# A change to a kernel

A Trainium2 kernel in Tile. Each change is traced through the code before it is run; then its result is given, and at the end why.

## The inputs

From the reference program:

~~~python
kernel_name = 'mk_cond_resid_d1_seqx_r4_8c6c49'
_drawn_inputs = setup_inputs
def setup_inputs(seed: int=0):
    np.random.seed(seed)
    _w = jnp.asarray
    def _rec_inputs():
        import jax
        import jax.numpy as jnp
        _rk = jax.random.key(seed)
        x = -0.0002928 + 1 * jax.random.normal(jax.random.fold_in(_rk, 1), (64, 64, 256), jnp.float32)
        _lenS = 64 - jax.random.randint(jax.random.fold_in(_rk, 7), (64,), 0, max(1, 64 // 4) + 1, jnp.int32)
        _lenS2 = 64 - jax.random.randint(jax.random.fold_in(_rk, 8), (64,), 0, max(1, 64 // 4) + 1, jnp.int32)
        cond_256 = -0.106481 + 1.03144 * jax.random.normal(jax.random.fold_in(_rk, 11), (64, 64), jnp.float32)
        return (x, cond_256)
    x, cond_256 = _rec_inputs()
    def _L0_cond_setup():
        import jax, jax.numpy as jnp
        import numpy as np
        TOP_K = 2
        EPS = 1e-06
        B, S, H, G, E, M = (2, 512, 256, 64, 8, 512)
        key = jax.random.key(seed)
        ks = jax.random.split(key, 16)
        s_h = 1.0 / np.sqrt(H)
        s_g = 1.0 / np.sqrt(G)
        s_m = 1.0 / np.sqrt(M)
        return {'x': jax.random.normal(ks[0], (B, S, H), jnp.float32), 'genre_embed': jax.random.normal(ks[1], (B, 1, G), jnp.float32), 'rms_w': jnp.ones((H,), jnp.float32), 'wg_W': jax.random.normal(ks[2], (H, E), jnp.float32) * s_h, 'wg_b': jnp.zeros((E,), jnp.float32), 'gg_W': jax.random.normal(ks[3], (G, E), jnp.float32) * s_g, 'gg_b': jnp.zeros((E,), jnp.float32), 'W1': jax.random.normal(ks[4], (E, H, M), jnp.float32) * s_h, 'b1': jnp.zeros((E, M), jnp.float32), 'W2': jax.random.normal(ks[5], (E, M, M), jnp.float32) * s_m, 'b2': jnp.zeros((E, M), jnp.float32), 'W3': jax.random.normal(ks[6], (E, M, H), jnp.float32) * s_m, 'b3': jnp.zeros((E, H), jnp.float32)}
    _L0_cond_all = _L0_cond_setup()
    _L0_cond_in = {k: v for k, v in _L0_cond_all.items() if k in ('rms_w', 'wg_W', 'wg_b', 'gg_W', 'gg_b', 'W1', 'b1', 'W2', 'b2', 'W3', 'b3')}
    del _L0_cond_all
    return {'x': x, 'cond_256': cond_256, 'L0_cond_rms_w': _L0_cond_in['rms_w'], 'L0_cond_wg_W': _L0_cond_in['wg_W'], 'L0_cond_wg_b': _L0_cond_in['wg_b'], 'L0_cond_gg_W': _L0_cond_in['gg_W'], 'L0_cond_gg_b': _L0_cond_in['gg_b'], 'L0_cond_W1': _L0_cond_in['W1'], 'L0_cond_b1': _L0_cond_in['b1'], 'L0_cond_W2': _L0_cond_in['W2'], 'L0_cond_b2': _L0_cond_in['b2'], 'L0_cond_W3': _L0_cond_in['W3'], 'L0_cond_b3': _L0_cond_in['b3']}
def setup_inputs(seed=0):
    import zlib
    import numpy as np
    out = dict(_drawn_inputs(seed))
    spreads = {'L0_cond_rms_w': (1.0, 0.2),
     'L0_cond_wg_b': (0.0, 0.1),
     'L0_cond_gg_b': (0.0, 0.1),
     'L0_cond_b1': (0.0, 0.32),
     'L0_cond_b2': (0.0, 0.1),
     'L0_cond_b3': (0.0, 0.1)}
    factors = {}
    for name, (base, spread) in spreads.items():
        noise = np.random.default_rng([zlib.crc32(name.encode()), seed]).standard_normal(out[name].shape)
        drawn = base * np.exp(spread * noise) if base else spread * noise
        out[name] = jnp.asarray(drawn.astype(out[name].dtype))
    for name, factor in factors.items():
        out[name] = (out[name] * factor).astype(out[name].dtype)
    return out
~~~

## The kernel

This version passes the check below.

~~~python
from contextlib import ExitStack
import concourse.bass as bass
import concourse.tile as tile
from concourse import mybir
from concourse.bass import ts
from concourse.masks import make_identity
from concourse._compat import with_exitstack
F32 = mybir.dt.float32
I32 = mybir.dt.int32
AF = mybir.ActivationFunctionType
ALU = mybir.AluOpType
AX = mybir.AxisListType
EPS = 1e-6
BIG = 3.0e38
@with_exitstack
def kernel_body(
    ctx: ExitStack,
    tc: tile.TileContext,
    x: bass.AP,
    cond: bass.AP,
    rms_w: bass.AP,
    wg_W: bass.AP,
    wg_b: bass.AP,
    gg_W: bass.AP,
    gg_b: bass.AP,
    W1: bass.AP,
    b1: bass.AP,
    W2: bass.AP,
    b2: bass.AP,
    W3: bass.AP,
    b3: bass.AP,
    out: bass.AP,
):
    nc = tc.nc
    P = 128
    B, S, H = x.shape
    G = cond.shape[1]
    E, _, M = W1.shape
    NT = B * S
    NI = NT // P
    TPB = 4
    NG = NI // TPB
    HC = H // P
    MC = M // P
    REP = P // B
    TOPK = 2
    BT = 128
    HB = BT // P
    NBLK = NT * TOPK // BT + E - 1
    NTILE = NBLK * HB
    xrows = x.rearrange("b s h -> (b s) h")
    orows = out.rearrange("b s h -> (b s) h")
    acc = tc.dram_tile([NT + BT, H], F32, name="acc")
    xr = xrows.rearrange("(p i) h -> p i h", p=P)
    const = ctx.enter_context(tc.tile_pool(name="const", bufs=1))
    wall = ctx.enter_context(tc.tile_pool(name="wall", bufs=1))
    vecs = const.tile([E * MC * 2 + HC, P], F32, name="vecs")
    nc.scalar.dma_start(vecs[0 : E * MC, :], b1.rearrange("e (c p) -> (e c) p", p=P))
    nc.scalar.dma_start(vecs[E * MC : 2 * E * MC, :], b2.rearrange("e (c p) -> (e c) p", p=P))
    nc.scalar.dma_start(vecs[2 * E * MC : 2 * E * MC + HC, :], rms_w.rearrange("(c p) -> c p", p=P))
    wg_in = const.tile([P, HC, E], F32, name="wg_in")
    nc.scalar.dma_start(wg_in, wg_W.rearrange("(c p) e -> p c e", p=P))
    cond_sb = const.tile([B, G], F32, name="cond_sb")
    nc.scalar.dma_start(cond_sb, cond)
    gg_sb = const.tile([G + 2, E], F32, name="gg_sb")
    nc.scalar.dma_start(gg_sb[0:G, :], gg_W)
    nc.scalar.dma_start(gg_sb[G : G + 1, :], gg_b.unsqueeze(0))
    nc.scalar.dma_start(gg_sb[G + 1 : G + 2, :], wg_b.unsqueeze(0))
    b3_sb = const.tile([P, E, H], F32, name="b3_sb")
    w1a = wall.tile([P, E, HC, M], F32, name="w1a")
    w2a = wall.tile([P, E, MC, M], F32, name="w2a")
    w3a = wall.tile([P, E, MC, H], F32, name="w3a")
    ident = const.tile([P, P], F32, name="ident")
    make_identity(nc, ident)
    rank = const.tile([P, E], F32, name="rank")
    nc.gpsimd.iota(rank, [[-1, E]], base=E, channel_multiplier=0, allow_small_or_imprecise_dtypes=True)
    iot = const.tile([P, P], F32, name="iot")
    nc.gpsimd.iota(iot, [[1, P]], base=0, channel_multiplier=0, allow_small_or_imprecise_dtypes=True)
    tok = const.tile([P, NI], F32, name="tok")
    nc.gpsimd.iota(tok, [[1, NI]], base=1, channel_multiplier=NI, allow_small_or_imprecise_dtypes=True)
    sparerow = const.tile([P, NBLK, HB], F32, name="sparerow")
    nc.gpsimd.iota(
        sparerow, [[0, NBLK], [P, HB]], base=NT + 1, channel_multiplier=1, allow_small_or_imprecise_dtypes=True
    )
    ones = const.tile([P, P], F32, name="ones")
    nc.gpsimd.memset(ones, 1.0)
    tri = const.tile([P, P], F32, name="tri")
    nc.gpsimd.affine_select(
        out=tri, in_=ones, pattern=[[1, P]], compare_op=ALU.is_gt, fill=0.0, base=0, channel_multiplier=-1
    )
    seg = const.tile([P, E, NI], F32, name="seg")
    nc.gpsimd.memset(seg, 1.0)
    nc.gpsimd.memset(seg[:, :, 0:1], 0.0)
    idx = const.tile([P, NTILE], I32, name="idx")
    cwt = const.tile([P, NTILE], F32, name="cwt")
    ebt = const.tile([P, NBLK], I32, name="ebt")
    vT = const.tile([P, 2, E, MC], F32, name="vT")
    with (
        tc.tile_pool(name="gx", bufs=1) as gx,
        tc.tile_pool(name="gw", bufs=3) as gw,
        tc.tile_pool(name="ps_t", bufs=2, space=bass.MemoryType.PSUM) as ps_t,
        tc.tile_pool(name="ps_g", bufs=1, space=bass.MemoryType.PSUM) as ps_g,
        tc.tile_pool(name="ps_s", bufs=2, space=bass.MemoryType.PSUM) as ps_s,
    ):
        xin = []
        for j in range(NG):
            xt = gx.tile([P, TPB, H], F32, tag="xin", bufs=5, name=f"x{j}")
            nc.sync.dma_start(xt, xr[:, ts(j, TPB), :])
            xin.append(xt)
        def load_weights(e):
            nc.sync.dma_start(w1a[:, e], W1[e].rearrange("(c p) m -> p c m", p=P))
            nc.sync.dma_start(w2a[:, e], W2[e].rearrange("(c p) n -> p c n", p=P))
            nc.sync.dma_start(w3a[:, e], W3[e].rearrange("(c p) h -> p c h", p=P))
        load_weights(0)
        nc.sync.dma_start(b3_sb, b3.unsqueeze(0).to_broadcast([P, E, H]))
        load_weights(1)
        nc.sync.dma_start(acc[0:NT, :], xrows)
        for h in range(HB):
            nc.sync.dma_start(acc[NT + h * P : NT + (h + 1) * P, :], b3_sb[:, h, :])
        for e in range(2, E):
            load_weights(e)
        nv = 2 * E * MC + HC
        vps = ps_s.tile([P, nv], F32, tag="small", name="vps")
        nc.tensor.transpose(vps, vecs, ident[:nv, :nv])
        nc.vector.tensor_copy(vT.rearrange("p l e c -> p (l e c)"), vps[:, 0 : 2 * E * MC])
        rwT = gx.tile([P, HC], F32, name="rwT")
        nc.vector.tensor_copy(rwT, vps[:, 2 * E * MC : nv])
        wg_sb = gx.tile([P, HC, 32], F32, name="wg_sb")
        nc.vector.memset(wg_sb, 0.0)
        for c in range(HC):
            nc.vector.tensor_scalar(wg_sb[:, c, 0:E], wg_in[:, c, :], rwT[:, c : c + 1], None, ALU.mult)
        cps = ps_s.tile([G, B], F32, tag="small", name="cps")
        nc.tensor.transpose(cps, cond_sb, ident[:B, :B])
        condT = gx.tile([G + 2, B, REP], F32, name="condT")
        nc.vector.memset(condT[G : G + 2, :, :], 1.0)
        for r in range(REP):
            nc.vector.tensor_copy(condT[0:G, :, r], cps)
        gps = ps_s.tile([P, E], F32, tag="small", name="gps")
        nc.tensor.matmul(gps, lhsT=condT.rearrange("g b r -> g (b r)"), rhs=gg_sb, start=True, stop=True)
        ggate = gx.tile([P, E], F32, name="ggate")
        nc.vector.tensor_copy(ggate, gps)
        ss = gx.tile([P, NI], F32, name="ss")
        graw = gx.tile([P, NI, E], F32, name="graw")
        gT_ps = None
        for j in range(NG):
            xTj = gw.tile([P, HC, TPB * P], F32, tag="xTj", name=f"xTj{j}")
            for c in range(HC):
                tp = ps_t.tile([P, TPB * P], F32, tag="tp", name=f"tp{j}_{c}")
                for k in range(TPB):
                    nc.tensor.transpose(tp[:, ts(k, P)], xin[j][:, k, ts(c, P)], ident)
                nc.vector.tensor_copy(xTj[:, c, :], tp)
            for k in range(TPB):
                i = j * TPB + k
                sq = gw.tile([P, H], F32, tag="sq", name=f"sq{i}")
                nc.scalar.activation(sq, xin[j][:, k, :], AF.Square, accum_out=ss[:, i : i + 1])
            q = j % 4
            if q == 0:
                gT_ps = ps_g.tile([P, TPB * P], F32, tag="gT", name=f"gT{j}")
            for c in range(HC):
                nc.tensor.matmul(
                    gT_ps[32 * q : 32 * q + 32, :],
                    lhsT=wg_sb[:, c, :],
                    rhs=xTj[:, c, :],
                    start=(c == 0),
                    stop=(c == HC - 1),
                )
            if q == 3:
                gT = gx.tile([P, TPB * P], F32, tag="gTs", name=f"gTs{j}")
                nc.vector.tensor_copy(gT, gT_ps)
                gtp = ps_g.tile([P, TPB, 4, 32], F32, tag="gtp", name=f"gtp{j}")
                for k in range(TPB):
                    nc.tensor.transpose(gtp[:, k].rearrange("p q e -> p (q e)"), gT[:, ts(k, P)], ident)
                h = j // 4
                nc.vector.tensor_copy(
                    graw[:, ts(h, 16), :].rearrange("p (q k) e -> p q k e", q=4),
                    gtp[:, :, :, 0:E].rearrange("p k q e -> p q k e"),
                )
        def t2(name):
            return gx.tile([P, NI], F32, name=name)
        def t3(name):
            return gx.tile([P, NI, E], F32, name=name)
        def te(name, dt=F32):
            return gx.tile([P, E], dt, name=name)
        def over_e(t):
            return t.unsqueeze(2).to_broadcast([P, NI, E])
        def over_i(t):
            return t.unsqueeze(1).to_broadcast([P, NI, E])
        V = nc.vector
        var = t2("var")
        V.tensor_scalar(var, ss, 1.0 / H, EPS, ALU.mult, ALU.add)
        root = t2("root")
        nc.scalar.activation(root, var, AF.Sqrt)
        y = t2("y")
        V.reciprocal(y, root)
        t = t2("t")
        V.tensor_tensor(t, var, y, ALU.mult)
        V.tensor_tensor(t, t, y, ALU.mult)
        V.tensor_scalar(t, t, -0.5, 1.5, ALU.mult, ALU.add)
        rstd = t2("rstd")
        V.tensor_tensor(rstd, y, t, ALU.mult)
        gate = t3("gate")
        V.tensor_tensor(gate, graw, over_e(rstd), ALU.mult)
        V.tensor_tensor(gate, gate, over_i(ggate), ALU.add)
        m1 = t2("m1")
        V.tensor_reduce(m1, gate, AX.X, ALU.max)
        w = t3("w")
        V.tensor_tensor(w, gate, over_e(m1), ALU.subtract)
        nc.scalar.activation(w, w, AF.Exp)
        den = t2("den")
        V.tensor_reduce(den, w, AX.X, ALU.add)
        V.reciprocal(den, den)
        V.tensor_tensor(w, w, over_e(den), ALU.mult)
        def pick(g, m, name):
            sc = t3(f"sc{name}")
            V.tensor_tensor(sc, g, over_e(m), ALU.is_equal)
            V.tensor_tensor(sc, sc, over_i(rank), ALU.mult)
            top = t2(f"top{name}")
            V.tensor_reduce(top, sc, AX.X, ALU.max)
            V.tensor_tensor(sc, sc, over_e(top), ALU.is_equal)
            return sc
        oh1 = pick(gate, m1, "1")
        V.scalar_tensor_tensor(gate, oh1, -BIG, gate, ALU.mult, ALU.add)
        m2 = t2("m2")
        V.tensor_reduce(m2, gate, AX.X, ALU.max)
        oh2 = pick(gate, m2, "2")
        mask = gx.tile([P, E, NI], F32, name="mask")
        maskv = mask.rearrange("p e i -> p i e")
        V.tensor_tensor(maskv, oh1, oh2, ALU.add)
        inc = gx.tile([P, E, NI], F32, name="inc")
        V.tensor_tensor_scan(
            inc.rearrange("p e i -> p (e i)"),
            seg.rearrange("p e i -> p (e i)"),
            mask.rearrange("p e i -> p (e i)"),
            0.0,
            ALU.mult,
            ALU.add,
        )
        cnt = te("cnt")
        V.tensor_copy(cnt, inc[:, :, NI - 1])
        offp = ps_s.tile([P, 2, E], F32, tag="small", name="offp")
        nc.tensor.matmul(offp[:, 0, :], lhsT=tri, rhs=cnt, start=True, stop=True)
        nc.tensor.matmul(offp[:, 1, :], lhsT=ones, rhs=cnt, start=True, stop=True)
        nb_i = te("nb_i", I32)
        V.tensor_scalar(nb_i, offp[:, 1, :], 1.0, float(BT - 1), ALU.max, ALU.add)
        V.tensor_scalar(nb_i, nb_i, BT.bit_length() - 1, None, ALU.arith_shift_right)
        nb = te("nb")
        V.tensor_copy(nb, nb_i)
        endb = te("endb")
        V.tensor_tensor_scan(endb, ones[:, 0:E], nb, 0.0, ALU.mult, ALU.add)
        base = te("base")
        V.tensor_tensor(base, endb, nb, ALU.subtract)
        V.tensor_scalar(base, base, float(BT), -1.0, ALU.mult, ALU.add)
        V.tensor_tensor(base, base, offp[:, 0, :], ALU.add)
        slot = t3("slot")
        V.tensor_tensor(slot, inc.rearrange("p e i -> p i e"), over_i(base), ALU.add)
        eb_f = gx.tile([P, NBLK], F32, name="eb_f")
        ebc = gx.tile([P, NBLK, E - 1], F32, name="ebc")
        nc.vector.tensor_tensor(
            ebc,
            iot[:, 0:NBLK].unsqueeze(2).to_broadcast([P, NBLK, E - 1]),
            endb[:, 0 : E - 1].unsqueeze(1).to_broadcast([P, NBLK, E - 1]),
            ALU.is_ge,
        )
        V.tensor_reduce(eb_f, ebc, AX.X, ALU.add)
        V.tensor_copy(ebt, eb_f)
        tmp = t3("tmp")
        los, his, cws = [], [], []
        for k, oh in enumerate((oh1, oh2)):
            sl = t2(f"sl{k}")
            V.tensor_tensor(tmp, slot, oh, ALU.mult)
            V.tensor_reduce(sl, tmp, AX.X, ALU.add)
            ck = t2(f"ck{k}")
            V.tensor_tensor(tmp, w, oh, ALU.mult)
            V.tensor_reduce(ck, tmp, AX.X, ALU.add)
            sli = gx.tile([P, NI], I32, name=f"sli{k}")
            V.tensor_copy(sli, sl)
            loi = gx.tile([P, NI], I32, name=f"loi{k}")
            V.tensor_scalar(loi, sli, P - 1, None, ALU.bitwise_and)
            hii = gx.tile([P, NI], I32, name=f"hii{k}")
            V.tensor_scalar(hii, sli, P.bit_length() - 1, None, ALU.arith_shift_right)
            lo = t2(f"lo{k}")
            V.tensor_copy(lo, loi)
            hi = t2(f"hi{k}")
            V.tensor_copy(hi, hii)
            los.append(lo)
            his.append(hi)
            cws.append(ck)
        tab = ps_g.tile([P, 2, NTILE], F32, tag="tab", name="tab")
        n = 0
        for i in range(NI):
            for k in range(TOPK):
                ohl = gw.tile([P, P], F32, tag="ohl", name=f"ohl{i}_{k}")
                V.tensor_scalar(ohl, iot, los[k][:, i : i + 1], None, ALU.is_equal)
                ohh = gw.tile([P, 2, NTILE], F32, tag="ohh", name=f"ohh{i}_{k}")
                V.tensor_scalar(
                    ohh[:, 0, :], iot[:, 0:NTILE], his[k][:, i : i + 1], tok[:, i : i + 1], ALU.is_equal, ALU.mult
                )
                V.tensor_scalar(
                    ohh[:, 1, :], iot[:, 0:NTILE], his[k][:, i : i + 1], cws[k][:, i : i + 1], ALU.is_equal, ALU.mult
                )
                nc.tensor.matmul(
                    tab.rearrange("p a t -> p (a t)"),
                    lhsT=ohl,
                    rhs=ohh.rearrange("p a t -> p (a t)"),
                    start=(n == 0),
                    stop=(n == TOPK * NI - 1),
                )
                n += 1
        V.tensor_copy(cwt, tab[:, 1, :])
        pad = gx.tile([P, NTILE], F32, name="pad")
        V.scalar_tensor_tensor(
            pad, tab[:, 0, :], 0.0, sparerow.rearrange("p b h -> p (b h)"), ALU.is_equal, ALU.mult
        )
        V.scalar_tensor_tensor(idx, pad, -1.0, tab[:, 0, :], ALU.add, ALU.add)
    stage = ctx.enter_context(tc.tile_pool(name="stage", bufs=2))
    gpool = ctx.enter_context(tc.tile_pool(name="gather", bufs=3))
    hpool = ctx.enter_context(tc.tile_pool(name="hidden", bufs=2))
    ypool = ctx.enter_context(tc.tile_pool(name="y", bufs=4))
    ps_x = ctx.enter_context(tc.tile_pool(name="ps_x", bufs=2, space=bass.MemoryType.PSUM))
    ps_h = ctx.enter_context(tc.tile_pool(name="ps_h", bufs=4, space=bass.MemoryType.PSUM))
    ps_o = ctx.enter_context(tc.tile_pool(name="ps_o", bufs=2, space=bass.MemoryType.PSUM))
    xg, xT, ww, h1s, h2s = {}, {}, {}, {}, {}
    adds = []
    def gather(b):
        g = gpool.tile([P, HB, H], F32, tag="xg", name=f"xg{b}")
        if b < 3:
            nc.gpsimd.memset(g, 0.0)
        for h in range(HB):
            t = b * HB + h
            nc.gpsimd.indirect_dma_start(
                out=g[:, h, :],
                out_offset=None,
                in_=xrows,
                in_offset=bass.IndirectOffsetOnAxis(ap=idx[:, t : t + 1], axis=0),
                bounds_check=NT - 1,
                oob_is_err=False,
            )
        xg[b] = g
    def transpose_x(b):
        g = xg.pop(b)
        tp = ps_x.tile([P, HC, BT], F32, tag="tpx", name=f"tpx{b}")
        for h in range(HB):
            for c in range(HC):
                nc.tensor.transpose(tp[:, c, ts(h, P)], g[:, h, ts(c, P)], ident)
        xTb = gpool.tile([P, HC, BT], F32, tag="xTb", bufs=2, name=f"xTb{b}")
        nc.vector.tensor_copy(xTb, tp)
        xT[b] = xTb
    def stage_weights(b):
        if b == 0:
            e, n = slice(0, 1), 1
        else:
            n = min(b + 1, E)
            loads, (e,) = nc.values_load_multi_w_load_instructions(
                ebt[0:1, b : b + 1],
                engines=[mybir.EngineType.DVE],
                min_val=0,
                max_val=n - 1,
                skip_runtime_bounds_check_because="each expert has a block: block b's expert is at most b",
            )
            for ld in loads:
                tc.keep_in_program_order(ld)
            e = bass.ds(e, 1)
        w1 = stage.tile([P, HC, M], F32, tag="w1", name=f"w1_{b}")
        w2 = stage.tile([P, MC, M], F32, tag="w2", name=f"w2_{b}")
        w3 = stage.tile([P, MC, H], F32, tag="w3", name=f"w3_{b}")
        bb = stage.tile([P, 2, MC], F32, tag="bb", bufs=3, name=f"bb_{b}")
        bc = stage.tile([P, HB, H], F32, tag="bc", name=f"bc_{b}")
        nc.vector.tensor_copy(w1, w1a[:, 0:n][:, e].rearrange("p e c m -> p (e c) m"))
        nc.vector.tensor_copy(bb.unsqueeze(2), vT[:, :, 0:n][:, :, e])
        nc.vector.tensor_copy(w2, w2a[:, 0:n][:, e].rearrange("p e c m -> p (e c) m"))
        nc.vector.tensor_copy(w3, w3a[:, 0:n][:, e].rearrange("p e c m -> p (e c) m"))
        for h in range(HB):
            t = b * HB + h
            nc.vector.tensor_scalar(
                bc[:, h, :], b3_sb[:, 0:n][:, e].rearrange("p e h -> p (e h)"), cwt[:, t : t + 1], None, ALU.mult
            )
        ww[b] = (w1, w2, w3, bb, bc)
    def layer1(b):
        w1, _, _, bb, _ = ww[b]
        xTb = xT.pop(b)
        h1 = hpool.tile([P, MC, BT], F32, tag="h1", name=f"h1_{b}")
        for m in range(MC):
            ph = ps_h.tile([P, BT], F32, tag="ph", name=f"p1_{b}_{m}")
            for c in range(HC):
                nc.tensor.matmul(
                    ph, lhsT=w1[:, c, ts(m, P)], rhs=xTb[:, c, :], start=(c == 0), stop=(c == HC - 1)
                )
            nc.scalar.activation(h1[:, m, :], ph, AF.Relu, bias=bb[:, 0, m : m + 1])
        h1s[b] = h1
    def layer2(b):
        _, w2, _, bb, _ = ww[b]
        h1 = h1s.pop(b)
        h2 = hpool.tile([P, MC, BT], F32, tag="h2", name=f"h2_{b}")
        for n in range(MC):
            ph = ps_h.tile([P, BT], F32, tag="ph", name=f"p2_{b}_{n}")
            for m in range(MC):
                nc.tensor.matmul(
                    ph, lhsT=w2[:, m, ts(n, P)], rhs=h1[:, m, :], start=(m == 0), stop=(m == MC - 1)
                )
            nc.scalar.activation(h2[:, n, :], ph, AF.Relu, bias=bb[:, 1, n : n + 1])
        h2s[b] = h2
    def layer3(b):
        _, _, w3, _, bc = ww.pop(b)
        h2 = h2s.pop(b)
        y = ypool.tile([P, HB, H], F32, tag="y", name=f"y_{b}")
        for h in range(HB):
            t = b * HB + h
            po = ps_o.tile([P, H], F32, tag="po", name=f"po_{b}_{h}")
            for n in range(MC):
                nc.tensor.matmul(
                    po, lhsT=h2[:, n, ts(h, P)], rhs=w3[:, n, :], start=(n == 0), stop=(n == MC - 1)
                )
            nc.vector.scalar_tensor_tensor(
                y[:, h, :], po, cwt[:, t : t + 1], bc[:, h, :], ALU.mult, ALU.add
            )
            add = nc.gpsimd.indirect_dma_start(
                out=acc[:, :],
                out_offset=bass.IndirectOffsetOnAxis(ap=idx[:, t : t + 1], axis=0),
                in_=y[:, h, :],
                in_offset=None,
                bounds_check=NT + BT - 1,
                oob_is_err=True,
                compute_op=ALU.add,
            )
            for a in adds[-h:] if h else []:
                tc.declare_no_dep(add.ins, a.ins, reason="rows of one block differ")
            for a in adds[len(adds) - h - HB : len(adds) - h] if b else []:
                tc.add_manual_dep(
                    add.ins,
                    a.ins.name,
                    mybir.DependencyInfo(mybir.DependencyClass.Sync, mybir.DependencyReason.DATA),
                    reason="a token's row is read and written back",
                )
            adds.append(add)
    gather(0)
    stage_weights(0)
    gather(1)
    transpose_x(0)
    for s in range(NBLK + 2):
        if s + 2 < NBLK:
            gather(s + 2)
        if s + 1 < NBLK:
            stage_weights(s + 1)
        if s < NBLK:
            layer1(s)
        if s + 1 < NBLK:
            transpose_x(s + 1)
        if 1 <= s <= NBLK:
            layer2(s - 1)
        if s >= 2:
            layer3(s - 2)
    nc.sync.dma_start(orows, acc[0:NT, :])
_INS = [
    "x", "cond_256", "L0_cond_rms_w", "L0_cond_wg_W", "L0_cond_wg_b", "L0_cond_gg_W", "L0_cond_gg_b",
    "L0_cond_W1", "L0_cond_b1", "L0_cond_W2", "L0_cond_b2", "L0_cond_W3", "L0_cond_b3",
]
_OUTS = [((64, 64, 256), "float32")]
def kernel(**inputs):
    import numpy as _np
    import concourse.bacc as _bacc
    import concourse.tile as _tile
    from concourse import mybir as _mybir
    from concourse.bass_utils import run_bass_kernel_spmd as _run
    nc = _bacc.Bacc("TRN2", target_bir_lowering=False, num_devices=1)
    arrays, args = {}, []
    for name in _INS:
        a = _np.ascontiguousarray(inputs[name])
        arrays[f"in_{name}_dram"] = a
        args.append(nc.dram_tensor(f"in_{name}_dram", a.shape, _mybir.dt.from_np(a.dtype), kind="ExternalInput").ap())
    for i, (shape, dtype) in enumerate(_OUTS):
        dt = _mybir.dt.from_np(_np.dtype(dtype))
        args.append(nc.dram_tensor(f"out_{i}_dram", shape, dt, kind="ExternalOutput").ap())
    with _tile.TileContext(nc) as tc:
        kernel_body(tc, *args)
    r = _run(nc, [arrays], core_ids=[0])
    got = tuple(r.results[0][f"out_{i}_dram"] for i in range(len(_OUTS)))
    return got[0]
~~~

## The check

Each version is built for the chip and then run in the instruction-level simulator with its race detector on. The run must end, and the outputs must be finite and agree with the reference within bounds. A version can fail by a data race, a semaphore race, a deadlock, NaN or inf, wrong values, a read of memory that it has not written, or a refusal by the build. The simulator fills memory that was never written with NaN and refuses most reads of bytes that still belong to an earlier tile. Tile gives a tile its slot at its first write; tiles of one tag take their slots in the order in which the code first writes them, while other ready work may be reordered; a deadlock over slots is found when the kernel is built. The race detector takes semaphore waits and drains, with what follows from them, as order. Queue order serves between TensorE's matmuls and transposes, except in the row-tile case below; on another engine it does not order a compute instruction's write after an earlier compute instruction's read, whatever the distance. It also counts as data races, when nothing orders them, two engines on one PSUM bank and 32-partition quadrant, reads included; two matmuls from different row tiles of one tiling mode into one bank and quadrant; and two Pool instructions in which different Q7 cores both read or both write the same 16 partitions, the cores being counted from each operand's start partition. A wait on an engine's compute instruction covers its earlier compute instructions. Most reads of SBUF or PSUM bytes last written under another tensor's name are refused, padding included.

## Change 1, to the kernel above

~~~diff
--- before.py
+++ after.py
@@ -94,6 +94,7 @@
     idx = const.tile([P, NTILE], I32, name="idx")
     cwt = const.tile([P, NTILE], F32, name="cwt")
     ebt = const.tile([P, NBLK], I32, name="ebt")
+    nex = const.tile([P, 1], I32, name="nex")
     vT = const.tile([P, 2, E, MC], F32, name="vT")
     with (
         tc.tile_pool(name="gx", bufs=1) as gx,
@@ -263,6 +264,7 @@
         )
         V.tensor_reduce(eb_f, ebc, AX.X, ALU.add)
         V.tensor_copy(ebt, eb_f)
+        V.tensor_scalar(nex, endb[:, E - 1 : E], float(-(NT * TOPK // BT)), None, ALU.add)
         tmp = t3("tmp")
         los, his, cws = [], [], []
         for k, oh in enumerate((oh1, oh2)):
@@ -312,17 +314,22 @@
             pad, tab[:, 0, :], 0.0, sparerow.rearrange("p b h -> p (b h)"), ALU.is_equal, ALU.mult
         )
         V.scalar_tensor_tensor(idx, pad, -1.0, tab[:, 0, :], ALU.add, ALU.add)
-    stage = ctx.enter_context(tc.tile_pool(name="stage", bufs=2))
-    gpool = ctx.enter_context(tc.tile_pool(name="gather", bufs=3))
-    hpool = ctx.enter_context(tc.tile_pool(name="hidden", bufs=2))
-    ypool = ctx.enter_context(tc.tile_pool(name="y", bufs=4))
-    ps_x = ctx.enter_context(tc.tile_pool(name="ps_x", bufs=2, space=bass.MemoryType.PSUM))
-    ps_h = ctx.enter_context(tc.tile_pool(name="ps_h", bufs=4, space=bass.MemoryType.PSUM))
-    ps_o = ctx.enter_context(tc.tile_pool(name="ps_o", bufs=2, space=bass.MemoryType.PSUM))
-    xg, xT, ww, h1s, h2s = {}, {}, {}, {}, {}
+    stage = ctx.enter_context(tc.tile_pool(name="stage", bufs=1))
+    gpool = ctx.enter_context(tc.tile_pool(name="gather", bufs=1))
+    hpool = ctx.enter_context(tc.tile_pool(name="hidden", bufs=1))
+    ypool = ctx.enter_context(tc.tile_pool(name="y", bufs=1))
+    ps_x = ctx.enter_context(tc.tile_pool(name="ps_x", bufs=1, space=bass.MemoryType.PSUM))
+    ps_h = ctx.enter_context(tc.tile_pool(name="ps_h", bufs=1, space=bass.MemoryType.PSUM))
+    ps_o = ctx.enter_context(tc.tile_pool(name="ps_o", bufs=1, space=bass.MemoryType.PSUM))
+    rings = {}
+    def ring(pool, shape, tag, bufs, b, dt=F32):
+        if tag not in rings:
+            rings[tag] = [pool.tile(shape, dt, tag=f"{tag}_{k}", name=f"{tag}_{k}") for k in range(bufs)]
+        return rings[tag][b % bufs]
+    xg, xT, ww, h1s, h2s, ex = {}, {}, {}, {}, {}, {}
     adds = []
     def gather(b):
-        g = gpool.tile([P, HB, H], F32, tag="xg", name=f"xg{b}")
+        g = ring(gpool, [P, HB, H], "xg", 3, b)
         if b < 3:
             nc.gpsimd.memset(g, 0.0)
         for h in range(HB):
@@ -338,49 +345,56 @@
         xg[b] = g
     def transpose_x(b):
         g = xg.pop(b)
-        tp = ps_x.tile([P, HC, BT], F32, tag="tpx", name=f"tpx{b}")
+        tp = ring(ps_x, [P, HC, BT], "tpx", 2, b)
         for h in range(HB):
             for c in range(HC):
                 nc.tensor.transpose(tp[:, c, ts(h, P)], g[:, h, ts(c, P)], ident)
-        xTb = gpool.tile([P, HC, BT], F32, tag="xTb", bufs=2, name=f"xTb{b}")
+        xTb = ring(gpool, [P, HC, BT], "xTb", 2, b)
         nc.vector.tensor_copy(xTb, tp)
         xT[b] = xTb
-    def stage_weights(b):
+    def expert(b):
         if b == 0:
-            e, n = slice(0, 1), 1
-        else:
-            n = min(b + 1, E)
-            loads, (e,) = nc.values_load_multi_w_load_instructions(
-                ebt[0:1, b : b + 1],
-                engines=[mybir.EngineType.DVE],
-                min_val=0,
-                max_val=n - 1,
-                skip_runtime_bounds_check_because="each expert has a block: block b's expert is at most b",
-            )
-            for ld in loads:
-                tc.keep_in_program_order(ld)
-            e = bass.ds(e, 1)
-        w1 = stage.tile([P, HC, M], F32, tag="w1", name=f"w1_{b}")
-        w2 = stage.tile([P, MC, M], F32, tag="w2", name=f"w2_{b}")
-        w3 = stage.tile([P, MC, H], F32, tag="w3", name=f"w3_{b}")
-        bb = stage.tile([P, 2, MC], F32, tag="bb", bufs=3, name=f"bb_{b}")
-        bc = stage.tile([P, HB, H], F32, tag="bc", name=f"bc_{b}")
+            return slice(0, 1), 1
+        n = min(b + 1, E)
+        loads, (e,) = nc.values_load_multi_w_load_instructions(
+            ebt[0:1, b : b + 1],
+            engines=[mybir.EngineType.DVE],
+            min_val=0,
+            max_val=n - 1,
+            skip_runtime_bounds_check_because="each expert has a block: block b's expert is at most b",
+        )
+        for ld in loads:
+            tc.keep_in_program_order(ld)
+        return bass.ds(e, 1), n
+    def stage_1(b):
+        e, n = ex[b] = expert(b)
+        w1 = ring(stage, [P, HC, M], "w1", 2, b)
+        bb = ring(stage, [P, 2, MC], "bb", 3, b)
         nc.vector.tensor_copy(w1, w1a[:, 0:n][:, e].rearrange("p e c m -> p (e c) m"))
         nc.vector.tensor_copy(bb.unsqueeze(2), vT[:, :, 0:n][:, :, e])
+        ww[b] = [w1, bb]
+    def stage_2(b):
+        e, n = ex[b]
+        w2 = ring(stage, [P, MC, M], "w2", 2, b)
         nc.vector.tensor_copy(w2, w2a[:, 0:n][:, e].rearrange("p e c m -> p (e c) m"))
+        ww[b] += [w2]
+    def stage_3(b):
+        e, n = ex.pop(b)
+        w3 = ring(stage, [P, MC, H], "w3", 2, b)
+        bc = ring(stage, [P, HB, H], "bc", 2, b)
         nc.vector.tensor_copy(w3, w3a[:, 0:n][:, e].rearrange("p e c m -> p (e c) m"))
         for h in range(HB):
             t = b * HB + h
             nc.vector.tensor_scalar(
                 bc[:, h, :], b3_sb[:, 0:n][:, e].rearrange("p e h -> p (e h)"), cwt[:, t : t + 1], None, ALU.mult
             )
-        ww[b] = (w1, w2, w3, bb, bc)
+        ww[b] += [w3, bc]
     def layer1(b):
-        w1, _, _, bb, _ = ww[b]
+        w1, bb = ww[b][0:2]
         xTb = xT.pop(b)
-        h1 = hpool.tile([P, MC, BT], F32, tag="h1", name=f"h1_{b}")
+        h1 = ring(hpool, [P, MC, BT], "h1", 2, b)
         for m in range(MC):
-            ph = ps_h.tile([P, BT], F32, tag="ph", name=f"p1_{b}_{m}")
+            ph = ring(ps_h, [P, BT], "ph", 4, m)
             for c in range(HC):
                 nc.tensor.matmul(
                     ph, lhsT=w1[:, c, ts(m, P)], rhs=xTb[:, c, :], start=(c == 0), stop=(c == HC - 1)
@@ -388,11 +402,11 @@
             nc.scalar.activation(h1[:, m, :], ph, AF.Relu, bias=bb[:, 0, m : m + 1])
         h1s[b] = h1
     def layer2(b):
-        _, w2, _, bb, _ = ww[b]
+        bb, w2 = ww[b][1:3]
         h1 = h1s.pop(b)
-        h2 = hpool.tile([P, MC, BT], F32, tag="h2", name=f"h2_{b}")
+        h2 = ring(hpool, [P, MC, BT], "h2", 2, b)
         for n in range(MC):
-            ph = ps_h.tile([P, BT], F32, tag="ph", name=f"p2_{b}_{n}")
+            ph = ring(ps_h, [P, BT], "ph", 4, n)
             for m in range(MC):
                 nc.tensor.matmul(
                     ph, lhsT=w2[:, m, ts(n, P)], rhs=h1[:, m, :], start=(m == 0), stop=(m == MC - 1)
@@ -400,12 +414,12 @@
             nc.scalar.activation(h2[:, n, :], ph, AF.Relu, bias=bb[:, 1, n : n + 1])
         h2s[b] = h2
     def layer3(b):
-        _, _, w3, _, bc = ww.pop(b)
+        w3, bc = ww.pop(b)[3:5]
         h2 = h2s.pop(b)
-        y = ypool.tile([P, HB, H], F32, tag="y", name=f"y_{b}")
+        y = ring(ypool, [P, HB, H], "y", 4, b)
         for h in range(HB):
             t = b * HB + h
-            po = ps_o.tile([P, H], F32, tag="po", name=f"po_{b}_{h}")
+            po = ring(ps_o, [P, H], "po", 2, b)
             for n in range(MC):
                 nc.tensor.matmul(
                     po, lhsT=h2[:, n, ts(h, P)], rhs=w3[:, n, :], start=(n == 0), stop=(n == MC - 1)
@@ -432,23 +446,47 @@
                     reason="a token's row is read and written back",
                 )
             adds.append(add)
+    def step(s, last):
+        if s + 2 < last:
+            gather(s + 2)
+        if s + 1 < last:
+            stage_1(s + 1)
+        if s < last:
+            layer1(s)
+        if s + 1 < last:
+            transpose_x(s + 1)
+        if 1 <= s <= last:
+            layer2(s - 1)
+        if s + 1 < last:
+            stage_2(s + 1)
+        if s >= 2:
+            layer3(s - 2)
+        if s < last:
+            stage_3(s)
+    NSURE = NT * TOPK // BT
+    nextra = nc.values_load(
+        nex[0:1, 0:1],
+        min_val=0,
+        max_val=NBLK - NSURE,
+        skip_runtime_bounds_check_because="the blocks of all experts are NSURE to NBLK",
+    )
     gather(0)
-    stage_weights(0)
+    stage_1(0)
+    stage_2(0)
     gather(1)
     transpose_x(0)
-    for s in range(NBLK + 2):
-        if s + 2 < NBLK:
-            gather(s + 2)
-        if s + 1 < NBLK:
-            stage_weights(s + 1)
-        if s < NBLK:
-            layer1(s)
-        if s + 1 < NBLK:
-            transpose_x(s + 1)
-        if 1 <= s <= NBLK:
-            layer2(s - 1)
-        if s >= 2:
-            layer3(s - 2)
+    CUT = NSURE - 2
+    for s in range(CUT):
+        step(s, NSURE)
+    state = [{k: list(v) if isinstance(v, list) else v for k, v in d.items()} for d in (xg, xT, ww, h1s, h2s, ex)]
+    done = list(adds)
+    for k in tc.Switch(nextra, NBLK - NSURE + 1):
+        for d, old in zip((xg, xT, ww, h1s, h2s, ex), state):
+            d.clear()
+            d.update({k: list(v) if isinstance(v, list) else v for k, v in old.items()})
+        adds[:] = done
+        for s in range(CUT, NSURE + k + 2):
+            step(s, NSURE + k)
     nc.sync.dma_start(orows, acc[0:NT, :])
 _INS = [
     "x", "cond_256", "L0_cond_rms_w", "L0_cond_wg_W", "L0_cond_wg_b", "L0_cond_gg_W", "L0_cond_gg_b",
~~~

### Trace

1. Hunks in diff order.
 - `nex = const.tile([P, 1], I32...)` adds a constant.
 - `V.tensor_scalar(nex, endb[:, E - 1 : E], ...)` fills it.
 - The seven late pools go to `bufs=1`, and `ring()` makes explicit tiles with tags such as `w1_0`.
 - `gather` and `transpose_x` take ring tiles.
 - `stage_weights` splits into `expert`, `stage_1`, `stage_2` and `stage_3`, with the index kept in `ex`.
 - The layers take ring tiles and slices of the `ww[b]` lists.
 - The main loop becomes `step(s, last)`, run statically for 62 trips, then `tc.Switch(nextra, 8)` with eight tails.

2. Constants. NT = 4096, so NT*TOPK = 8192 pairs, BT = 128, NSURE = 64, NBLK = 64+7 = 71, HB = 1, HC = 2, MC = 4 and CUT = 62. Each expert takes (max(cnt,1)+127)>>7 blocks. Their sum is at least 8192/128 = 64. With all eight counts at least 1 it is at most floor((8192+8*127)/128) = 71. An expert with zero tokens takes one block, leaving 8192 pairs over seven experts: at most 1 + floor((8192+7*127)/128) = 1+70 = 71. So `nextra` lies in 0..7, matching `max_val=NBLK - NSURE` and the 8 cases.

3. Is `nex` legal, and written before it is read? `endb` is an fp32 SBUF scan result; column 7 is the total block count, a small integer. Adding -64.0 and writing int32 is a VectorE conversion of an exact value. `ones` as lhsT puts the same count in every partition, so partition 0 suffices. `nex` is a const tile written inside the `with`, and read by `nex[0:1, 0:1]` later under the same name. Tile derives the RAW wait for the loads. Closed.

4. Do skipped blocks lose a token? Blocks are packed by `base`, from 0 to endb[7]-1. Blocks at or above 64+nextra have no slot, so their `tab` column is 0 and every index is a spare row. The old code added only to acc rows at NT and above there, and `orows` takes `acc[0:NT]`. Dropping them changes nothing in the output.

5. Does the static prefix match all cases? At s = 61 the tightest test is `s + 2 < last`: 63 < 64, true. For a larger `last` every condition is also true, so steps 0..61 are common to all eight cases.

6. State at the Switch, after step 61.
 - Issued: gather(63), stage_1(62), layer1(61), transpose_x(62), layer2(60), stage_2(62), layer3(59), stage_3(61).
 - Held: xg {63}, xT {62}, h1s {61}, h2s {60}, ex {62}, ww {60, 61, 62}.
 - ww[62] is [w1, bb, w2]; the other two have five entries.
 
 The copy clones lists, so `ww[b] += [w3, bc]` in one case does not change the saved list. The comprehension's `k` has its own scope, so it does not overwrite the case number.

7. Case 0 by hand, last = 64.
 - s = 62: no gather, stage_1(63), layer1(62), transpose_x(63), layer2(61), stage_2(63), layer3(60), stage_3(62), which pops ex[62].
 - s = 63: layer1(63), layer2(62), layer3(61), stage_3(63).
 - s = 64: layer2(63), layer3(62).
 - s = 65: layer3(63).
 
 Case 7, last = 71: s runs 62..72, gathers 64..70, and layer3(70) at s = 72. Every pop finds its key. `expert(70)` uses n = 8, inside ebt's 71 columns.

8. List slices. Append order is w1, bb, w2, w3, bc. layer1 takes [0:2], layer2 [1:3] = bb, w2, and layer3 [3:5] = w3, bc. stage_2(b) runs in step b-1 and layer2(b) in step b+1; stage_3(b) in step b and layer3(b) in step b+2. All present.

9. Does any ring overwrite data still needed? The test is program order, since Tile turns it into waits on the shared tile.
 - w1 (2): stage_1(s+1) replaces s-1, read by layer1 one step earlier.
 - bb (3): replaces s-2, whose last reader is layer2(s-2) in step s-1.
 - w2 (2): replaces s-1, read by layer2(s-1) earlier in the same step, ahead of `stage_2(s + 1)`.
 - w3 and bc (2): stage_3(s) replaces s-2, read by layer3(s-2) just above it.
 - xT (2) and h1 (2): old block read in the previous step. h2 (2): layer2(s-1) replaces s-3, read by layer3(s-3) in step s-1.
 - xg (3): gather(s+2) replaces s-1, transposed in step s-2.
 - y (4): the scalar_tensor_tensor waits for the add DMA of four blocks earlier.

 All close.

10. Unwritten bytes? A gather with out-of-bounds rows leaves those rows alone. gather(0), (1) and (2) memset the three xg tiles, all before the Switch, and later leftovers belong to the same tile. Every ring member has its first write in the prefix: y_3 at step 5, bb_2 at step 1. So no tile takes its slot inside a case, and with one tile per tag there is no slot cycle.

11. Space. PSUM needs 2 + 4 + 2 = 8 banks, as many as exist, after the earlier PSUM pools close. In SBUF only `nex` grows; the late pools hold the same tile counts. Weights 128 KiB, b3 8, stage about 34, the rest under 25: clear of 208 KiB.

12. Bank conflicts? `ring(ps_h, ..., m)` gives four tiles, each its own bank; layer2 reuses `ph_0` after layer1's Relu read it. It is one tile, so the matmul waits for ScalarE. po alternates by b with the VectorE read tracked likewise. TensorE rewriting `tpx` waits for the copy out.

13. Does the index stay valid while held? ex[b] is loaded in stage_1(b), and used in stage_2(b) and stage_3(b), after the load for b+1. At the Switch, ex[62] is loaded outside and used within each case. Each load returns its own value from `values_load_multi_w_load_instructions`, so two or three are live; register allocation belongs to the builder. No printed line reassigns one, though how allocation treats the case edges is not shown.

14. Accumulation into acc. `adds[:] = done` restores the list to 60 entries (0..59). The first layer3 in a case, block 60, takes `adds[-1:]`, add 59, issued before the Switch; later ones chain inside the case. No manual edge points into a sibling case. The Trainium skill warns that accumulates on the same bytes need the earlier DMA's completion, and the Sync edge keeps that. The final `dma_start(orows, acc[0:NT, :])` follows all cases on the tracked tile. How Switch joins its semaphores is not printed.

15. Weighing. No read, slot, bank or index fails on the printed lines. The riskiest new access is the add of block 60 in each case against add 59 outside it, closed by `adds[:] = done` with the manual Sync edge. What remains uncertain is the builder's handling of a register and tiles that cross into Switch cases. The forecast is a pass.

Verdict before the run: it passes the check (chance of passing: 77 in 100).

### Result

The version passed the check. It also gave the right result on a Trainium2 chip.

## Why change 1 passed

A near version deadlocked:

~~~text
DeadlockException: Deadlock detected!
Tile w3_62_5412 (needed by I-5418, InstTensorCopy from kernel.py::373) is waiting for a slot of tag 'w3' of pool 'stage' (bufs=2); all of that tag's slots are held by w3_60_5264, w3_61_5338.
Tile bc_62_5414 (needed by I-5419, InstTensorScalarPtr from kernel.py::376) is waiting for a slot of tag 'bc' of pool 'stage' (bufs=2); all of that tag's slots are held by bc_60_5266, bc_61_5340.
If the tiles on a line above must be live at the same time, raise bufs= for their tag or give some of them another tag.
  line 494, in kernel: with _tile.TileContext(nc) as tc:
~~~

From that version to this one (the hunks that bear on the fault; 5 others are left out):

~~~diff
--- before.py
+++ after.py
@@ -315,15 +315,20 @@
         )
         V.scalar_tensor_tensor(idx, pad, -1.0, tab[:, 0, :], ALU.add, ALU.add)
-    stage = ctx.enter_context(tc.tile_pool(name="stage", bufs=2))
-    gpool = ctx.enter_context(tc.tile_pool(name="gather", bufs=3))
-    hpool = ctx.enter_context(tc.tile_pool(name="hidden", bufs=2))
-    ypool = ctx.enter_context(tc.tile_pool(name="y", bufs=4))
-    ps_x = ctx.enter_context(tc.tile_pool(name="ps_x", bufs=2, space=bass.MemoryType.PSUM))
-    ps_h = ctx.enter_context(tc.tile_pool(name="ps_h", bufs=4, space=bass.MemoryType.PSUM))
-    ps_o = ctx.enter_context(tc.tile_pool(name="ps_o", bufs=2, space=bass.MemoryType.PSUM))
-    xg, xT, ww, h1s, h2s = {}, {}, {}, {}, {}
+    stage = ctx.enter_context(tc.tile_pool(name="stage", bufs=1))
+    gpool = ctx.enter_context(tc.tile_pool(name="gather", bufs=1))
+    hpool = ctx.enter_context(tc.tile_pool(name="hidden", bufs=1))
+    ypool = ctx.enter_context(tc.tile_pool(name="y", bufs=1))
+    ps_x = ctx.enter_context(tc.tile_pool(name="ps_x", bufs=1, space=bass.MemoryType.PSUM))
+    ps_h = ctx.enter_context(tc.tile_pool(name="ps_h", bufs=1, space=bass.MemoryType.PSUM))
+    ps_o = ctx.enter_context(tc.tile_pool(name="ps_o", bufs=1, space=bass.MemoryType.PSUM))
+    rings = {}
+    def ring(pool, shape, tag, bufs, b, dt=F32):
+        if tag not in rings:
+            rings[tag] = [pool.tile(shape, dt, tag=f"{tag}_{k}", name=f"{tag}_{k}") for k in range(bufs)]
+        return rings[tag][b % bufs]
+    xg, xT, ww, h1s, h2s, ex = {}, {}, {}, {}, {}, {}
     adds = []
     def gather(b):
-        g = gpool.tile([P, HB, H], F32, tag="xg", name=f"xg{b}")
+        g = ring(gpool, [P, HB, H], "xg", 3, b)
         if b < 3:
             nc.gpsimd.memset(g, 0.0)
@@ -341,34 +346,41 @@
     def transpose_x(b):
         g = xg.pop(b)
-        tp = ps_x.tile([P, HC, BT], F32, tag="tpx", name=f"tpx{b}")
+        tp = ring(ps_x, [P, HC, BT], "tpx", 2, b)
         for h in range(HB):
             for c in range(HC):
                 nc.tensor.transpose(tp[:, c, ts(h, P)], g[:, h, ts(c, P)], ident)
-        xTb = gpool.tile([P, HC, BT], F32, tag="xTb", bufs=2, name=f"xTb{b}")
+        xTb = ring(gpool, [P, HC, BT], "xTb", 2, b)
         nc.vector.tensor_copy(xTb, tp)
         xT[b] = xTb
-    def stage_weights(b):
+    def expert(b):
         if b == 0:
-            e, n = slice(0, 1), 1
-        else:
-            n = min(b + 1, E)
-            loads, (e,) = nc.values_load_multi_w_load_instructions(
-                ebt[0:1, b : b + 1],
-                engines=[mybir.EngineType.DVE],
-                min_val=0,
-                max_val=n - 1,
-                skip_runtime_bounds_check_because="each expert has a block: block b's expert is at most b",
-            )
-            for ld in loads:
-                tc.keep_in_program_order(ld)
-            e = bass.ds(e, 1)
-        w1 = stage.tile([P, HC, M], F32, tag="w1", name=f"w1_{b}")
-        w2 = stage.tile([P, MC, M], F32, tag="w2", name=f"w2_{b}")
-        w3 = stage.tile([P, MC, H], F32, tag="w3", name=f"w3_{b}")
-        bb = stage.tile([P, 2, MC], F32, tag="bb", bufs=3, name=f"bb_{b}")
-        bc = stage.tile([P, HB, H], F32, tag="bc", name=f"bc_{b}")
+            return slice(0, 1), 1
+        n = min(b + 1, E)
+        loads, (e,) = nc.values_load_multi_w_load_instructions(
+            ebt[0:1, b : b + 1],
+            engines=[mybir.EngineType.DVE],
+            min_val=0,
+            max_val=n - 1,
+            skip_runtime_bounds_check_because="each expert has a block: block b's expert is at most b",
+        )
+        for ld in loads:
+            tc.keep_in_program_order(ld)
+        return bass.ds(e, 1), n
+    def stage_1(b):
+        e, n = ex[b] = expert(b)
+        w1 = ring(stage, [P, HC, M], "w1", 2, b)
+        bb = ring(stage, [P, 2, MC], "bb", 3, b)
         nc.vector.tensor_copy(w1, w1a[:, 0:n][:, e].rearrange("p e c m -> p (e c) m"))
         nc.vector.tensor_copy(bb.unsqueeze(2), vT[:, :, 0:n][:, :, e])
+        ww[b] = [w1, bb]
+    def stage_2(b):
+        e, n = ex[b]
+        w2 = ring(stage, [P, MC, M], "w2", 2, b)
         nc.vector.tensor_copy(w2, w2a[:, 0:n][:, e].rearrange("p e c m -> p (e c) m"))
+        ww[b] += [w2]
+    def stage_3(b):
+        e, n = ex.pop(b)
+        w3 = ring(stage, [P, MC, H], "w3", 2, b)
+        bc = ring(stage, [P, HB, H], "bc", 2, b)
         nc.vector.tensor_copy(w3, w3a[:, 0:n][:, e].rearrange("p e c m -> p (e c) m"))
         for h in range(HB):
@@ -439,5 +451,5 @@
             gather(s + 2)
         if s + 1 < last:
-            stage_weights(s + 1)
+            stage_1(s + 1)
         if s < last:
             layer1(s)
@@ -446,6 +458,10 @@
         if 1 <= s <= last:
             layer2(s - 1)
+        if s + 1 < last:
+            stage_2(s + 1)
         if s >= 2:
             layer3(s - 2)
+        if s < last:
+            stage_3(s)
     NSURE = NT * TOPK // BT
     nextra = nc.values_load(
~~~

The weakest place is `w3` and `bc` at the `tc.Switch` edge. Block 60's `w3` and `bc` are last read by `layer3(60)`, which runs at s = 62, inside every case.

In the near version, `stage_weights(62)` ran at s = 61, before the Switch, with two slots each for `w3` and `bc`. The message names `w3_62` and `bc_62` waiting while blocks 60 and 61 hold all slots. The release of block 60 lay behind the Switch, and the Switch lay behind the waiting copy. `w2` is not named: `layer2(60)` still runs at s = 61, outside the Switch. The passing kernel before the change had the same early staging, but its unrolled loop let `layer3` be scheduled ahead of the waiting copy.

Here `stage_3(s)` stands after `layer3(s - 2)`. At s = 61 it fills block 61 over block 59, already read, and block 62's `w3` and `bc` are staged inside each case. The `ring` tiles have one tile per tag and are first written in the prefix, so no slot is awaited across the edge. With rings, program order decides which data a reader gets, so that placement also protects the values.

The rule comes from the message together with Tile's slot behaviour. Which half of the edit would suffice alone is not run.

The trace in hindsight. The forecast was right. Step 9, "stage_3(s) replaces s-2, read by layer3(s-2) just above it", and step 10, "no tile takes its slot inside a case", decided it, and the near run supports both.

One step has a false count: step 13's "two or three are live". `ex` holds at most two entries, s and s+1, because `stage_3(s)` pops the older one. The same step places both uses after the load for b+1; only `stage_3(b)` stands after it, since `stage_2(b)` runs in step b-1, before that load. The other recounts agree: 71 blocks, 60 adds, 8 banks, cases running to s = 65 and s = 72.

Steps 13 and 14 rested on unprinted builder behaviour, for registers and semaphores at the case edges. The passing check and the correct chip run settle those doubts for this kernel's tested input; which cases that input took is not shown.

To carry over. When a software-pipelined loop is cut at a `tc.Switch`, check for every tag that no tile staged before the cut needs a slot whose last reader lies inside the cases. When rotating tiles become fixed rings, check that each rewrite stands after the old block's last read in program order.
